# A change to a kernel

A Trainium2 kernel in Tile for eight cores. Each change is traced through the code before it is run; then its result is given, and at the end why.

## The inputs

From the reference program:

~~~python
kernel_name = 'mk_hybrid_d1_jaxref_r8_1fccc2'
~~~

The reference program's inputs, by name, type and shape, before any split over the cores:

~~~text
L0_attn_a_x: bfloat16 [8, 512, 128]
L0_attn_a_W_qkv: bfloat16 [128, 3072]
L0_attn_a_RF: bfloat16 [16, 64, 64]
L0_attn_a_W_out: bfloat16 [1024, 128]
L0_attn_a_b_out: bfloat16 [128]
L0_attn_b_w_qkvb: bfloat16 [3088, 128]
L0_attn_b_w_o: bfloat16 [128, 1024]
L0_attn_b_ln_g: bfloat16 [128]
L0_attn_b_ln_b: bfloat16 [128]
L0_ffn_Wr: bfloat16 [128, 8]
L0_ffn_W1: bfloat16 [8, 128, 512]
L0_ffn_W2: bfloat16 [8, 512, 128]
~~~

## The kernel

This version passes the check below. Lines that stand in the diff are not repeated here, as marked.

~~~python
import ml_dtypes
import numpy as np
from concourse import mybir
BF = mybir.dt.bfloat16
F32 = mybir.dt.float32
ACT = mybir.ActivationFunctionType
ALU = mybir.AluOpType
AX = mybir.AxisListType
RG = [list(range(8))]
def input_shard_spec():
    return {"L0_attn_a_x": (("core_a", "core_b", "hbm"), None, None)}
def _constants():
    p = np.arange(128)
    g, m, s = p // 32, (p // 8) % 4, p % 8
    c = {}
    c["ident"] = np.eye(128)
    same = m[:, None] == np.arange(4)[None, :]
    t = np.arange(8)
# ... lines 19 to 33 stand in the diff
        selE[2 * hp + p // 64, hp, p] = 1
    c["selE"] = selE.reshape(128, -1)
    selK = np.zeros((128, 8, 16))
    for hp in range(8):
# ... lines 38 to 43 stand in the diff
        o += v.shape[1]
    return np.concatenate([v.astype(np.float32) for v in c.values()], 1).astype(ml_dtypes.bfloat16), off
class _K:
    def __init__(self, tc, ins, outs, pools):
# ... lines 48 to 56 stand in the diff
        return self.ps.tile([128, 512], F32, name=name, tag="small", bufs=2)
    def evac(self, out, in_, relu=False, eng=None):
        nc = self.nc
        if eng is None:
            eng = ("a", "v")[self.turn % 2]
            self.turn += 1
        if eng == "a":
            nc.scalar.activation(out, in_, ACT.Relu if relu else ACT.Copy)
        elif relu:
# ... lines 66 to 84 stand in the diff
        nc, ins, cp = self.nc, self.ins, self.cp
        cst, off = _constants()
# ... lines 87 to 93 stand in the diff
        wqkv = ins["L0_attn_a_W_qkv"]
        self.wa = cp.tile([128, 3072], BF, name="wa")
        for j in range(3):
            nc.sync.dma_start(out=self.wa[:, j * 1024 : (j + 1) * 1024], in_=wqkv[:, j * 1024 : (j + 1) * 1024])
        self.rf = cp.tile([128, 8, 128], BF, name="rf")
        nc.gpsimd.memset(self.rf[:], 0.0)
        rfv = ins["L0_attn_a_RF"].rearrange("(hp two) d r -> two d hp r", two=2)
        for par in range(2):
            nc.scalar.dma_start(out=self.rf[par * 64 : par * 64 + 64, :, par * 64 : par * 64 + 64], in_=rfv[par])
        a, b = off["selT"]
        nc.scalar.dma_start(out=C[:, b:], in_=tab[:, b:])
        self.wo_a = cp.tile([128, 8, 128], BF, name="wo_a")
        nc.sync.dma_start(out=self.wo_a[:], in_=ins["L0_attn_a_W_out"].rearrange("(k p) d -> p k d", p=128))
        self.b_a = cp.tile([1, 128], BF, name="b_a")
        nc.sync.dma_start(out=self.b_a[:], in_=ins["L0_attn_a_b_out"].rearrange("(o d) -> o d", o=1))
        self.wr = cp.tile([128, 8], BF, name="wr")
        nc.sync.dma_start(out=self.wr[:], in_=ins["L0_ffn_Wr"][:, :])
        self.wr32 = cp.tile([128, 8], F32, name="wr32")
        self.w1 = cp.tile([128, 8, 512], BF, name="w1")
        self.w2 = cp.tile([128, 8, 4, 128], BF, name="w2")
        w1v = ins["L0_ffn_W1"].rearrange("e d f -> d e f")
        w2v = ins["L0_ffn_W2"].rearrange("e (k p) d -> p e k d", p=128)
        for j in range(4):
            nc.sync.dma_start(out=self.w1[:, 2 * j : 2 * j + 2], in_=w1v[:, 2 * j : 2 * j + 2])
            nc.sync.dma_start(out=self.w2[:, 2 * j : 2 * j + 2], in_=w2v[:, 2 * j : 2 * j + 2])
        wb = ins["L0_attn_b_w_qkvb"].rearrange("(hp two c) d -> two c hp d", two=2, c=193)
        self.wbn = cp.tile([128, 3, 8, 128], BF, name="wbn")
        for k in range(3):
            for par in range(2):
                nc.sync.dma_start(out=self.wbn[par * 64 : par * 64 + 64, k], in_=wb[par, k * 64 : k * 64 + 64])
        self.wbb = cp.tile([16, 128], BF, name="wbb")
        nc.sync.dma_start(out=self.wbb[:], in_=ins["L0_attn_b_w_qkvb"].rearrange("(h c) d -> c h d", c=193)[192])
        self.won = cp.tile([128, 8, 128], BF, name="won")
        nc.sync.dma_start(out=self.won[:], in_=ins["L0_attn_b_w_o"].rearrange("d (k c) -> d k c", c=128))
        nc.sync.dma_start(out=C[:, s0:b], in_=tab[:, s0:b])
        self.lgb = cp.tile([128, 2, 128], BF, name="lgb")
        for j, k in enumerate(("L0_attn_b_ln_g", "L0_attn_b_ln_b")):
# ... lines 131 to 136 stand in the diff
        nc.vector.tensor_copy(self.wr32[:], self.wr[:])
    def transposes(self, dst, srcs, relu=False):
        for j in range(0, len(srcs), 8):
            n = min(8, len(srcs) - j)
            pt = self.big()
            for k in range(n):
                self.nc.tensor.matmul(pt[:, k // 4, (k % 4) * 128 : (k % 4 + 1) * 128], srcs[j + k], self.c["ident"], start=True, stop=True)
# ... lines 144 to 165 stand in the diff
        self.transposes(wT, [self.wa[:, j * 128 : (j + 1) * 128] for j in range(16)])
        self.wf = self.cp.tile([128, 16, 128], BF, name="wf")
        for half in range(2):
            pt = self.big()
            for k in range(8):
                nc.tensor.matmul(pt[:, k // 4, (k % 4) * 128 : (k % 4 + 1) * 128], wT[:, half * 8 + k, :], self.rf[:, k, :], start=True, stop=True)
            self.evac(self.wf[:, half * 8 : half * 8 + 8, :], pt[:].rearrange("p a (b c) -> p (a b) c", c=128))
    def prep_b(self):
        nc = self.nc
        self.wbT = self.cp.tile([128, 24, 128], BF, name="wbT")
        self.transposes(self.wbT, [self.wbn[:, k, hp, :] for k in range(3) for hp in range(8)])
        self.wobT = self.cp.tile([128, 8, 128], BF, name="wobT")
        self.transposes(self.wobT, [self.won[:, k, :] for k in range(8)])
        pt = self.small()
        nc.tensor.matmul(pt[:, :16], self.wbb[:], self.c["ident"][:16, :16], start=True, stop=True)
        self.wbetaT = self.cp.tile([128, 16], BF, name="wbetaT")
# ... lines 182 to 189 stand in the diff
        wf = self.wf[:].rearrange("p a b -> p (a b)")
        for i in range(4):
            lhs = hT[:, i * 128 : (i + 1) * 128]
# ... lines 193 to 208 stand in the diff
                nc.tensor.matmul(ksp[:, hp : hp + 1], phik[:, i, hp * 128 : (hp + 1) * 128], c["ones"][:, :1], start=(i == 0), stop=(i == 3))
        kvp = self.big()
        for hp in range(8):
            for i in range(4):
                sl = slice(hp * 128, (hp + 1) * 128)
                nc.tensor.matmul(kvp[:, hp // 4, (hp % 4) * 128 : (hp % 4 + 1) * 128], v[:, i, sl], phik[:, i, sl], start=(i == 0), stop=(i == 3))
        ksbd = self.sb([128, 8, 16], BF, "ksbd")
        ks = self.sb([128, 8], F32, "ks")
        nc.vector.tensor_copy(ks[:], ksp[:, :8])
        nc.vector.tensor_tensor(ksbd[:], c["selK"].rearrange("p (a b) -> p a b", b=16), ks[:].unsqueeze(2).to_broadcast([128, 8, 16]), ALU.mult)
        kvT = self.sb([128, 8, 128], BF, "kvT")
        nc.vector.tensor_tensor(kvT[:], kvp[:].rearrange("p a (b c) -> p (a b) c", c=128), c["bd2"].unsqueeze(1).to_broadcast([128, 8, 128]), ALU.mult)
        np_ = self.small()
        for hp in range(8):
            nc.tensor.matmul(np_[:16, :], ksbd[:, hp, :], phiq[:, hp, :], start=(hp == 0), stop=(hp == 7))
        kwp = self.big()
        for hp in range(8):
# ... lines 226 to 234 stand in the diff
        for hp in range(0, 8, 2):
            pb = self.big()
# ... lines 237 to 359 stand in the diff
                for g in range(4):
                    t0 = i * 128 + g * 32
                    nc.tensor.matmul(
                        pg[g * 32 : g * 32 + 32, par, hp * 64 : hp * 64 + 64],
                        kq[par * 64 : par * 64 + 64, hp, 0, t0 : t0 + 32],
                        kq[par * 64 : par * 64 + 64, hp, :, t0 : t0 + 32],
                        start=True, stop=True, skip_group_check=True,
                    )
            gr = sb([128, 8, 2, 64], BF, "gr", bufs=2)
            nc.scalar.copy(gr[:].rearrange("p a b c -> p b a c"), pg[:].rearrange("p b (a c) -> p b a c", c=64))
            gr3 = gr[:].rearrange("p a b c -> p (a b) c")
            nc.vector.tensor_tensor(gr3, gr3, gm, ALU.mult)
# ... lines 372 to 508 stand in the diff
        tc.tile_pool(name="wk", bufs=1) as wk,
        tc.psum_pool(name="ps", bufs=1) as ps,
    ):
# ... lines 512 to 533 stand in the diff
~~~

## The check

Each version is built for the chip and then run in the instruction-level simulator with its race detector on. The run must end, and the outputs must be finite and agree with the reference within bounds. A version can fail by a data race, a semaphore race, a deadlock, NaN or inf, wrong values, a read of memory that it has not written, or a refusal by the build. The simulator fills memory that was never written with NaN and refuses most reads of bytes that still belong to an earlier tile. Tile gives a tile its slot at its first write; tiles of one tag take their slots in the order in which the code first writes them, while other ready work may be reordered; a deadlock over slots is found when the kernel is built.

## Change 1, to the kernel above

~~~diff
--- before.py
+++ after.py
@@ -19,15 +19,15 @@
     lt = s[:, None] < t[None, :]
     le = s[:, None] <= t[None, :]
     c["gmask"] = np.stack([same[:, :, None] & lt[:, None, :], same[:, :, None] & le[:, None, :]], 1).reshape(128, 64)
-    c["bmask"] = same
+    c["bmask"] = np.repeat(same, 8, 1)
     c["bones"] = (p[:, None] // 64) == np.arange(2)[None, :]
     c["bd2"] = (p[:, None] // 64) == (p[None, :] // 64)
-    sel = np.zeros((128, 8, 112))
-    sel[p, p % 8, 48 + p // 8] = 1
+    sel = np.zeros((128, 8, 48))
+    sel[p, p % 8, 16 + p // 8] = 1
     c["sel"] = sel.reshape(128, -1)
-    selT = np.zeros((2, 64, 4, 8, 128))
-    for i in range(4):
-        selT[:, i * 16 + p // 8, i, p % 8, p] = 1
+    selT = np.zeros((4, 2, 16, 2, 8, 128))
+    for i in range(2):
+        selT[:, i, p // 8, i, p % 8, p] = 1
     c["selT"] = selT.reshape(128, -1)
     selE = np.zeros((128, 8, 128))
     for hp in range(8):
@@ -38,6 +38,10 @@
         selK[p, hp, 2 * hp + p // 64] = 1
     c["selK"] = selK.reshape(128, -1)
     c["ones"] = np.ones((128, 128))
+    sel8 = np.zeros((128, 8, 128))
+    for e in range(8):
+        sel8[e, e, :] = 1
+    c["sel8"] = sel8.reshape(128, -1)
     off, o = {}, 0
     for k, v in c.items():
         off[k] = (o, o + v.shape[1])
@@ -48,9 +52,11 @@
         self.tc, self.nc, self.ins, self.out = tc, tc.nc, ins, outs[0]
         self.cp, self.wk, self.ps = pools
         self.turn = 0
-    SHARED = {"phik": "T1", "vb": "T1", "va": "T2", "lo": "T2", "phiq": "T3", "dw": "T3", "pqs": "T4", "kq": "T4"}
+    SHARED = {"phik": "T1", "kq": "T1", "va": "T2", "vb": "T2", "phiq": "T3", "lo": "T3", "pqs": "T4", "he": "T4"}
+    PAIR = ("T1", "T2", "T3", "T4")
     def sb(self, shape, dt, name, bufs=1, pool=None):
-        return (pool or self.wk).tile(shape, dt, name=name, tag=self.SHARED.get(name, name), bufs=bufs)
+        tag = self.SHARED.get(name, name)
+        return (pool or self.wk).tile(shape, dt, name=name, tag=tag, bufs=2 if tag in self.PAIR else bufs)
     def big(self, name="big"):
         return self.ps.tile([128, 2, 512], F32, name=name, tag="big", bufs=3)
     def small(self, name="small"):
@@ -66,19 +72,20 @@
             nc.vector.tensor_scalar_max(out, in_, 0.0)
         else:
             nc.vector.tensor_copy(out, in_)
-    def layernorm(self, src, name, eps=1e-5):
-        nc = self.nc
-        st = self.sb([128, 4, 6], F32, "ln_st")
-        mv = self.sb([128, 4, 2], F32, "ln_mv")
-        rs = self.sb([128, 4], F32, "ln_rs")
-        h = self.sb([128, 4, 128], F32, name)
-        for i in range(4):
+    def layernorm(self, src, name):
+        nc = self.nc
+        n = src.shape[1]
+        st = self.sb([128, n, 6], F32, "ln_st%d" % n, bufs=2)
+        mv = self.sb([128, n, 2], F32, "ln_mv%d" % n, bufs=2)
+        rs = self.sb([128, n], F32, "ln_rs%d" % n, bufs=2)
+        h = self.sb([128, n, 128], F32, name, bufs=2)
+        for i in range(n):
             nc.vector.bn_stats(st[:, i, :], src[:, i, :])
-        for i in range(4):
+        for i in range(n):
             nc.vector.bn_aggr(mv[:, i, :], st[:, i, :])
         nc.scalar.activation(rs[:], mv[:, :, 1], ACT.Ln, bias=self.eps[:])
         nc.scalar.activation(rs[:], rs[:], ACT.Exp, scale=-0.5)
-        for i in range(4):
+        for i in range(n):
             nc.vector.tensor_scalar(h[:, i, :], src[:, i, :], mv[:, i, 0:1], rs[:, i : i + 1], ALU.subtract, ALU.mult)
         return h
     def load(self):
@@ -87,7 +94,9 @@
         tab = nc.inline_tensor(cst, name="consts")
         C = cp.tile([128, cst.shape[1]], BF, name="C")
         self.x0 = cp.tile([128, 4, 128], BF, name="x0")
-        nc.sync.dma_start(out=self.x0[:], in_=ins["L0_attn_a_x"][0].rearrange("(i p) d -> p i d", p=128))
+        xv = ins["L0_attn_a_x"][0].rearrange("(j i q) d -> j q i d", j=8, i=4)
+        for j in range(8):
+            (nc.sync, nc.scalar)[j % 2].dma_start(out=self.x0[j * 16 : j * 16 + 16], in_=xv[j])
         s0 = off["sel"][0]
         nc.scalar.dma_start(out=C[:, :s0], in_=tab[:, :s0])
         self.c = {k: C[:, a:b] for k, (a, b) in off.items()}
@@ -131,6 +140,8 @@
             nc.gpsimd.dma_start(out=self.lgb[:, j, :], in_=ins[k].rearrange("(o d) -> o d", o=1).to_broadcast([128, 128]))
         self.eps = cp.tile([128, 1], F32, name="eps")
         nc.vector.memset(self.eps[:], 1e-5)
+        self.stab = cp.tile([16, 1], F32, name="stab")
+        nc.vector.memset(self.stab[:], 1e-6)
         nc.scalar.preload_act_table_set("natural_log_exp_and_others")
         self.id32 = cp.tile([128, 128], F32, name="id32")
         nc.vector.tensor_copy(self.id32[:], self.c["ident"])
@@ -144,22 +155,20 @@
             self.evac(dst[:, j : j + n, :], pt[:].rearrange("p a (b c) -> p (a b) c", c=128)[:, :n, :])
     def h_transposed(self, h32, name, f32_name=None, perm=False):
         nc = self.nc
+        n = h32.shape[1]
         pt = self.small()
-        for i in range(4):
+        for i in range(n):
             nc.tensor.matmul(pt[:, i * 128 : (i + 1) * 128], h32[:, i, :], self.id32[:], start=True, stop=True)
-        res = []
-        if name:
-            hT = self.sb([128, 512], BF, name)
-            if perm:
-                nc.scalar.copy(hT[:].rearrange("p (n t) -> p t n", t=8), pt[:].rearrange("p (t n) -> p t n", t=8))
-            else:
-                nc.scalar.copy(hT[:], pt[:])
-            res.append(hT)
+        hT = self.sb([128, n * 128], BF, name, bufs=2)
+        if perm:
+            nc.scalar.copy(hT[:].rearrange("p (i q t) -> p i t q", t=8, i=n), pt[:, : n * 128].rearrange("p (i t q) -> p i t q", t=8, i=n))
+        else:
+            nc.scalar.copy(hT[:], pt[:, : n * 128])
         if f32_name:
-            hT32 = self.sb([128, 512], F32, f32_name)
-            nc.vector.tensor_copy(hT32[:], pt[:])
-            res.append(hT32)
-        return res
+            hT32 = self.sb([128, n * 128], F32, f32_name, bufs=2)
+            nc.vector.tensor_copy(hT32[:], pt[:, : n * 128])
+            return hT, hT32
+        return (hT,)
     def prep_a(self):
         nc = self.nc
         wT = self.cp.tile([128, 16, 128], BF, name="waT")
@@ -182,8 +191,8 @@
         nc.vector.tensor_copy(self.wbetaT[:], pt[:, :16])
     def attn_a(self):
         nc, c = self.nc, self.c
-        h = self.layernorm(self.x0, "h32")
-        (hT,) = self.h_transposed(h, "hT")
+        h = self.layernorm(self.x0, "h32a")
+        (hT,) = self.h_transposed(h, "hTa")
         phik = self.sb([128, 4, 1024], BF, "phik")
         v = self.sb([128, 4, 1024], BF, "va")
         phiq = self.sb([128, 8, 512], BF, "phiq")
@@ -193,16 +202,16 @@
             pk = self.big()
             for j in range(2):
                 nc.tensor.matmul(pk[:, j], lhs, wf[:, 1024 + j * 512 : 1536 + j * 512], start=True, stop=True)
-            self.evac(phik[:, i, :], pk[:].rearrange("p a b -> p (a b)"), relu=True)
+            self.evac(phik[:, i, :], pk[:].rearrange("p a b -> p (a b)"), relu=True, eng="aava"[i])
             pv = self.big()
             for j in range(2):
                 nc.tensor.matmul(pv[:, j], lhs, self.wa[:, 2048 + j * 512 : 2560 + j * 512], start=True, stop=True)
-            self.evac(v[:, i, :], pv[:].rearrange("p a b -> p (a b)"))
+            self.evac(v[:, i, :], pv[:].rearrange("p a b -> p (a b)"), eng="vaav"[i])
         for hp in range(0, 8, 2):
             pq = self.big()
             for j in range(2):
                 nc.tensor.matmul(pq[:, j], wf[:, (hp + j) * 128 : (hp + j + 1) * 128], hT[:], start=True, stop=True)
-            self.evac(phiq[:, hp : hp + 2, :], pq[:], relu=True)
+            self.evac(phiq[:, hp : hp + 2, :], pq[:], relu=True, eng="ava"[hp // 2 % 3])
         ksp = self.small()
         for hp in range(8):
             for i in range(4):
@@ -226,9 +235,8 @@
             nc.tensor.matmul(kwp[:, hp // 4, (hp % 4) * 128 : (hp % 4 + 1) * 128], kvT[:, hp, :], self.wo_a[:, hp, :], start=True, stop=True)
         rn = self.sb([16, 512], BF, "rn")
         rn32 = self.sb([16, 512], F32, "rn32")
-        nc.vector.tensor_scalar_add(rn32[:], np_[:16, :], 1e-6)
-        with nc.allow_low_precision("bf16 normaliser"):
-            nc.vector.reciprocal(rn[:], rn32[:])
+        nc.scalar.activation(rn32[:], np_[:16, :], ACT.Ln, bias=self.stab[:])
+        nc.scalar.activation(rn[:], rn32[:], ACT.Exp, scale=-1.0)
         kvw = self.sb([128, 8, 128], BF, "kvw")
         nc.scalar.copy(kvw[:], kwp[:].rearrange("p a (b c) -> p (a b) c", c=128))
         pqs = self.sb([128, 8, 512], BF, "pqs")
@@ -237,123 +245,140 @@
             for j in range(2):
                 nc.tensor.matmul(pb[:, j], c["selE"].rearrange("p (a b) -> p a b", b=128)[:16, hp + j, :], rn[:], start=True, stop=True)
             nc.vector.tensor_tensor(pqs[:, hp : hp + 2, :], pb[:], phiq[:, hp : hp + 2, :], ALU.mult)
-        po = self.small()
-        for i in range(4):
-            o = po[:, i * 128 : (i + 1) * 128]
-            nc.tensor.matmul(o, c["ones"][:1, :], self.b_a[:], start=True, stop=False)
-            for hp in range(8):
-                nc.tensor.matmul(o, pqs[:, hp, i * 128 : (i + 1) * 128], kvw[:, hp, :], start=False, stop=(hp == 7))
-        x1 = self.sb([128, 4, 128], F32, "x1")
-        nc.vector.tensor_tensor(x1[:], po[:].rearrange("p (i d) -> p i d", d=128), self.x0[:], ALU.add)
-        return x1
-    def ffn(self, x, add_xT):
+        xs = []
+        for half in range(2):
+            po = self.small()
+            for i in range(2):
+                o = po[:, i * 128 : (i + 1) * 128]
+                tok = slice((half * 2 + i) * 128, (half * 2 + i + 1) * 128)
+                nc.tensor.matmul(o, c["ones"][:1, :], self.b_a[:], start=True, stop=False)
+                for hp in range(8):
+                    nc.tensor.matmul(o, pqs[:, hp, tok], kvw[:, hp, :], start=False, stop=(hp == 7))
+            x1 = self.sb([128, 2, 128], F32, "x1", bufs=2)
+            nc.vector.tensor_tensor(x1[:], po[:, :256].rearrange("p (i d) -> p i d", d=128), self.x0[:, half * 2 : half * 2 + 2], ALU.add)
+            xs.append(x1)
+        return xs
+    def router(self, hT32):
+        nc = self.nc
+        lp = self.small()
+        for i in range(2):
+            nc.tensor.matmul(lp[:, i * 8 : i * 8 + 8], hT32[:, i * 128 : (i + 1) * 128], self.wr32[:], start=True, stop=True)
+        lg = self.sb([128, 2, 8], F32, "lg", bufs=2)
+        nc.vector.tensor_copy(lg[:], lp[:, :16].rearrange("p (i e) -> p i e", e=8))
+        m8 = self.sb([128, 2, 8], F32, "m8", bufs=2)
+        for i in range(2):
+            nc.vector.max(m8[:, i, :], lg[:, i, :])
+        bc = lambda a: a.to_broadcast([128, 2, 8])
+        mk = self.sb([128, 2, 8], F32, "mk", bufs=2)
+        nc.vector.tensor_tensor(mk[:], lg[:], bc(m8[:, :, 1:2]), ALU.is_ge)
+        nc.vector.tensor_tensor(lg[:], lg[:], bc(m8[:, :, 0:1]), ALU.subtract)
+        ee = self.sb([128, 2, 8], F32, "ee", bufs=2)
+        nc.scalar.activation(ee[:], lg[:], ACT.Exp)
+        nc.vector.tensor_tensor(ee[:], ee[:], mk[:], ALU.mult)
+        sm = self.sb([128, 2], F32, "sm", bufs=2)
+        nc.vector.reduce_sum(sm[:], ee[:], AX.X)
+        nc.vector.reciprocal(sm[:], sm[:])
+        w = self.sb([128, 2, 8], F32, "w", bufs=2)
+        nc.vector.tensor_tensor(w[:], ee[:], bc(sm[:].unsqueeze(2)), ALU.mult)
+        return w
+    def ffn(self, x, combine):
         nc, c = self.nc, self.c
         h = self.layernorm(x, "h32")
-        hb = self.sb([128, 4, 128], BF, "hb")
-        nc.scalar.copy(hb[:], h[:])
-        (hT32,) = self.h_transposed(h, None, "hT32")
-        lp = self.small()
-        for i in range(4):
-            nc.tensor.matmul(lp[:, i * 8 : i * 8 + 8], hT32[:, i * 128 : (i + 1) * 128], self.wr32[:], start=True, stop=True)
-        lg = self.sb([128, 4, 8], F32, "lg")
-        nc.vector.tensor_copy(lg[:], lp[:, :32].rearrange("p (i e) -> p i e", e=8))
-        m8 = self.sb([128, 4, 8], F32, "m8")
-        for i in range(4):
-            nc.vector.max(m8[:, i, :], lg[:, i, :])
-        bc = lambda a: a.to_broadcast([128, 4, 8])
-        mk = self.sb([128, 4, 8], F32, "mk")
-        nc.vector.tensor_tensor(mk[:], lg[:], bc(m8[:, :, 1:2]), ALU.is_ge)
-        nc.vector.tensor_tensor(lg[:], lg[:], bc(m8[:, :, 0:1]), ALU.subtract)
-        ee = self.sb([128, 4, 8], F32, "ee")
-        nc.scalar.activation(ee[:], lg[:], ACT.Exp)
-        nc.vector.tensor_tensor(ee[:], ee[:], mk[:], ALU.mult)
-        sm = self.sb([128, 4], F32, "sm")
-        nc.vector.reduce_sum(sm[:], ee[:], AX.X)
-        nc.vector.reciprocal(sm[:], sm[:])
-        w = self.sb([128, 4, 8], F32, "w")
-        nc.vector.tensor_tensor(w[:], ee[:], bc(sm[:].unsqueeze(2)), ALU.mult)
-        dw = self.sb([128, 8, 4, 128], BF, "dw")
-        acc = self.small("acc")
-        if add_xT:
-            for i in range(4):
-                nc.tensor.matmul(acc[:, i * 128 : (i + 1) * 128], x[:, i, :], self.id32[:], start=(i == 0), stop=False, skip_group_check=True)
-        first = not add_xT
-        he = None
+        hT, hT32 = self.h_transposed(h, "hTf", "hT32")
+        w = self.router(hT32)
+        po = None
+        if not combine:
+            tp = self.small()
+            for i in range(2):
+                nc.tensor.matmul(tp[:8, i * 128 : (i + 1) * 128], w[:, i, :], self.id32[:], start=True, stop=True)
+            wT = self.sb([8, 256], BF, "wT", bufs=2)
+            nc.scalar.copy(wT[:], tp[:8, :256])
+            he = self.sb([128, 8, 256], BF, "he", bufs=2)
+            wb = self.sb([128, 8, 256], BF, "wb", bufs=2)
+            s8 = c["sel8"].rearrange("p (e c) -> p e c", e=8)
+            for q in range(2):
+                pb = self.big()
+                for k in range(4):
+                    nc.tensor.matmul(pb[:, k // 2, (k % 2) * 256 : (k % 2) * 256 + 256], s8[:8, q * 4 + k, :], wT[:], start=True, stop=True)
+                wq = wb[:, q * 4 : q * 4 + 4, :]
+                nc.scalar.copy(wq, pb[:].rearrange("p a (b c) -> p (a b) c", c=256))
+                nc.vector.tensor_tensor(he[:, q * 4 : q * 4 + 4, :], wq, hT[:].unsqueeze(1).to_broadcast([128, 4, 256]), ALU.mult)
+            po = self.small("po")
+        acc = x
         for e in range(8):
-            for i in range(4):
-                eng = nc.gpsimd if i == 3 else nc.vector
-                eng.tensor_scalar_mul(dw[:, e, i, :], c["ident"], w[:, i, e : e + 1])
-        for e in range(8):
-            if e % 2 == 0:
-                ph = self.big()
-                for k in range(2):
-                    for i in range(4):
-                        nc.tensor.matmul(ph[:, k, i * 128 : (i + 1) * 128], hb[:, i, :], dw[:, e + k, i, :], start=True, stop=True)
-                he = self.sb([128, 2, 512], BF, "he", bufs=2)
-                self.evac(he[:], ph[:])
-            hid = self.sb([128, 4, 512], BF, "hid", bufs=3)
-            for f in range(0, 4, 2):
-                pf = self.big()
-                for k in range(2):
-                    nc.tensor.matmul(pf[:, k], self.w1[:, e, (f + k) * 128 : (f + k + 1) * 128], he[:, e % 2, :], start=True, stop=True)
-                self.evac(hid[:, f : f + 2, :], pf[:], relu=True)
+            rhs = hT[:] if combine else he[:, e, :]
+            pf = self.big()
             for f in range(4):
-                nc.tensor.matmul(acc[:], self.w2[:, e, f, :], hid[:, f, :], start=first, stop=(e == 7 and f == 3), skip_group_check=True)
-                first = False
-        return acc
-    def exchange(self, x2T):
+                nc.tensor.matmul(pf[:, f // 2, (f % 2) * 256 : (f % 2) * 256 + 256], self.w1[:, e, f * 128 : (f + 1) * 128], rhs, start=True, stop=True)
+            hid = self.sb([128, 4, 256], BF, "hid", bufs=3)
+            self.evac(hid[:], pf[:].rearrange("p a (b c) -> p (a b) c", c=256), relu=True, eng="a" if combine else "aav"[e % 3])
+            if combine:
+                po = self.small("po")
+            for i in range(2):
+                for f in range(4):
+                    nc.tensor.matmul(
+                        po[:, i * 128 : (i + 1) * 128], hid[:, f, i * 128 : (i + 1) * 128], self.w2[:, e, f, :],
+                        start=(i == 0 and f == 0 and (combine or e == 0)), stop=(f == 3 and (combine or e == 7)), skip_group_check=True,
+                    )
+            if combine:
+                new = self.sb([128, 2, 128], F32, "facc", bufs=2)
+                for i in range(2):
+                    nc.vector.scalar_tensor_tensor(new[:, i, :], po[:, i * 128 : (i + 1) * 128], w[:, i, e : e + 1], acc[:, i, :], ALU.mult, ALU.add)
+                acc = new
+        if combine:
+            return acc
+        return po
+    def add(self, po, x, dt, name):
+        o = self.sb([128, 2, 128], dt, name, bufs=2)
+        self.nc.vector.tensor_tensor(o[:], po[:, :256].rearrange("p (i d) -> p i d", d=128), x[:], ALU.add)
+        return o
+    def exchange(self, x2):
         from concourse.kernels.custom_comms.mesh import tile_mesh_alltoall_device
-        rx = self.cp.tile([128, 8, 64], F32, name="rx")
-        tile_mesh_alltoall_device(self.tc, rx[:], x2T[:].rearrange("p (s n) -> p s n", s=8), replica_groups=RG)
-        nc = self.nc
-        pt = self.small()
-        rv = rx[:].rearrange("p t n -> p (t n)")
-        for i in range(4):
-            nc.tensor.matmul(pt[:, i * 128 : (i + 1) * 128], rv[:, i * 128 : (i + 1) * 128], self.id32[:], start=True, stop=True)
-        x2 = self.sb([128, 4, 128], F32, "x2")
-        nc.vector.tensor_copy(x2[:], pt[:].rearrange("p (i d) -> p i d", d=128))
-        return x2
+        rx = self.sb([128, 2, 128], F32, "rx", bufs=2)
+        tile_mesh_alltoall_device(self.tc, rx[:], x2[:], "R (S q) i d -> S (R q) i d", replica_groups=RG)
+        return rx
     def attn_b(self, x2):
         nc, c, sb = self.nc, self.c, self.sb
         h = self.layernorm(x2, "hB32")
-        (hT,) = self.h_transposed(h, "hT", perm=True)
-        kq = sb([128, 8, 2, 512], BF, "kq")
-        for hp in range(8):
+        (hT,) = self.h_transposed(h, "hTb", perm=True)
+        kq = sb([128, 8, 2, 256], BF, "kq", bufs=2)
+        for hp in range(0, 8, 2):
             pq = self.big()
-            nc.tensor.matmul(pq[:, 0], self.wbT[:, 8 + hp, :], hT[:], start=True, stop=True)
-            nc.tensor.matmul(pq[:, 1], self.wbT[:, hp, :], hT[:], start=True, stop=True)
+            for j in range(2):
+                nc.tensor.matmul(pq[:, j, 0:256], self.wbT[:, 8 + hp + j, :], hT[:], start=True, stop=True)
+                nc.tensor.matmul(pq[:, j, 256:512], self.wbT[:, hp + j, :], hT[:], start=True, stop=True)
             ex = sb([128, 2, 512], BF, "ex", bufs=2)
             nc.scalar.activation(ex[:], pq[:], ACT.Exp)
-            nc.gpsimd.tensor_scalar_min(ex[:], ex[:], 1.0)
-            nc.vector.scalar_tensor_tensor(kq[:, hp], pq[:], 0.0, ex[:], ALU.max, ALU.add)
-        v = sb([128, 4, 1024], BF, "vb")
+            nc.vector.tensor_scalar_min(ex[:], ex[:], 1.0)
+            nc.vector.scalar_tensor_tensor(kq[:, hp : hp + 2].rearrange("p a k t -> p a (k t)"), pq[:], 0.0, ex[:], ALU.max, ALU.add)
+        v = sb([128, 2, 1024], BF, "vb", bufs=2)
         wv = self.wbT[:, 16:24, :].rearrange("p a b -> p (a b)")
         sp = self.small()
-        for i in range(4):
+        for i in range(2):
             lhs = hT[:, i * 128 : (i + 1) * 128]
             pv = self.big()
             for j in range(2):
                 nc.tensor.matmul(pv[:, j], lhs, wv[:, j * 512 : (j + 1) * 512], start=True, stop=True)
             self.evac(v[:, i, :], pv[:].rearrange("p a b -> p (a b)"), eng="a")
             nc.tensor.matmul(sp[:, i * 16 : i * 16 + 16], lhs, self.wbetaT[:], start=True, stop=True)
-        cg = sb([128, 4, 2, 152], BF, "cg")
-        th = sb([128, 4, 16], F32, "th")
-        nc.vector.tensor_scalar(th[:], sp[:, :64].rearrange("p (i h) -> p i h", h=16), -1.0, 80.0, ALU.mult, ALU.min)
+        cg = sb([128, 2, 4, 76], BF, "cg", bufs=2)
+        th = sb([128, 2, 16], F32, "th", bufs=2)
+        nc.vector.tensor_scalar(th[:], sp[:, :32].rearrange("p (i h) -> p i h", h=16), -1.0, 80.0, ALU.mult, ALU.min)
         nc.scalar.activation(th[:], th[:], ACT.Exp)
         nc.vector.tensor_scalar_add(th[:], th[:], 1.0)
         with nc.allow_low_precision("bf16 gate"):
-            nc.vector.reciprocal(cg[:, :, :, 128:136], th[:].rearrange("p i (a b) -> p i a b", b=8))
+            nc.vector.reciprocal(cg[:, :, :, 64:68], th[:].rearrange("p i (a b) -> p i a b", b=4))
         s2 = self.small()
-        for i in range(4):
+        for i in range(2):
             for hp in range(8):
                 for k in range(2):
                     o = ((i * 2 + k) * 8 + hp) * 2
                     nc.tensor.matmul(s2[:, o : o + 2], kq[:, hp, k, i * 128 : (i + 1) * 128], c["bones"], start=True, stop=True)
-        s2v = s2[:, :128].rearrange("p (i k a b) -> p i k a b", i=4, k=2, a=2)
+        s2v = s2[:, :64].rearrange("p (i k a b) -> p i k a b", i=2, k=2, a=4)
         for k in range(2):
-            nc.vector.tensor_copy(cg[:, :, :, 136 + 8 * k : 144 + 8 * k], s2v[:, :, k])
+            nc.vector.tensor_copy(cg[:, :, :, 68 + 4 * k : 72 + 4 * k], s2v[:, :, k])
         gm = c["gmask"].unsqueeze(1).to_broadcast([128, 16, 64])
-        for i in range(4):
+        for i in range(2):
             pg = self.big()
             for hd in range(16):
                 par, hp = hd % 2, hd // 2
@@ -372,137 +397,123 @@
             g4 = gr[:].rearrange("p a b (k m t) -> p (a b k) m t", k=2, m=4)
             a1 = sb([128, 32, 2, 8], BF, "a1", bufs=2)
             nc.vector.tensor_tensor(a1[:], g4[:, :, 0:2, :], g4[:, :, 2:4, :], ALU.add)
-            dst = cg[:, i, :, 0:128].rearrange("p a (b t) -> p a b t", t=8)
-            a1v = a1[:].rearrange("p (a b) m t -> p a b m t", a=2)
-            for hh in range(2):
-                nc.vector.tensor_tensor(dst[:, hh], a1v[:, hh, :, 0, :], a1v[:, hh, :, 1, :], ALU.add)
-        sel = c["sel"].rearrange("p (s c) -> p s c", c=112)
-        G = sb([128, 8, 152], F32, "G")
-        for q in range(2):
-            pz = self.big()
-            for s in range(4):
-                for hh in range(2):
-                    for i in range(4):
-                        nc.tensor.matmul(
-                            pz[hh * 64 : hh * 64 + 64, s // 2, (s % 2) * 256 : (s % 2) * 256 + 152],
-                            sel[:, 4 * q + s, 48 - 16 * i : 112 - 16 * i], cg[:, i, hh, :],
-                            start=(i == 0), stop=(i == 3), skip_group_check=True,
-                        )
-            self.evac(G[:, 4 * q : 4 * q + 4, :], pz[:].rearrange("p a (b c) -> p (a b) c", c=256)[:, :, :152])
-        KQ = G[:, :, 0:128].rearrange("p s (h k t) -> p s h k t", h=8, k=2)
-        be, Sk, Sq = (G[:, :, 128 + 8 * j : 136 + 8 * j] for j in range(3))
-        iS = sb([128, 8, 8], F32, "iS")
+            dst = cg[:, i, :, 0:64].rearrange("p a (b t) -> p a b t", t=8)
+            a1v = a1[:].rearrange("p (a b) m t -> p a b m t", a=4)
+            for m in range(4):
+                nc.vector.tensor_tensor(dst[:, m], a1v[:, m, :, 0, :], a1v[:, m, :, 1, :], ALU.add)
+        sel = c["sel"].rearrange("p (s c) -> p s c", c=48)
+        G = sb([128, 8, 76], F32, "G", bufs=2)
+        pz = self.big()
+        for s in range(8):
+            for i in range(2):
+                for hq in range(4):
+                    o = pz[hq * 32 : hq * 32 + 32, s // 4, (s % 4) * 128 : (s % 4) * 128 + 76]
+                    nc.tensor.matmul(o, sel[:, s, 16 - 16 * i : 48 - 16 * i], cg[:, i, hq, :], start=(i == 0), stop=(i == 1), skip_group_check=True)
+        nc.scalar.copy(
+            G[:, :, 0:64].rearrange("p s (k t h) -> p s h k t", k=2, t=8).rearrange("p s h k t -> p s h (k t)"),
+            pz[:].rearrange("p a (b c) -> p (a b) c", c=128)[:, :, 0:64].rearrange("p s (h b) -> p s h b", h=4),
+        )
+        nc.vector.tensor_copy(G[:, :, 64:76], pz[:].rearrange("p a (b c) -> p (a b) c", c=128)[:, :, 64:76])
+        KQ = G[:, :, 0:64].rearrange("p s (k t h) -> p s k t h", k=2, t=8)
+        be, Sk, Sq = (G[:, :, 64 + 4 * j : 68 + 4 * j] for j in range(3))
+        iS = sb([128, 8, 4], F32, "iS", bufs=2)
         nc.vector.reciprocal(iS[:], Sk)
-        P = sb([128, 8, 8, 16], F32, "P")
-        nc.vector.tensor_tensor(P[:], G[:, :, 0:128].rearrange("p s (h b) -> p s h b", h=8), iS[:].unsqueeze(3).to_broadcast([128, 8, 8, 16]), ALU.mult)
-        D = sb([128, 8, 16], F32, "D")
-        nc.vector.reduce_sum(D[:], P[:].rearrange("p s h b -> p h b s"), AX.X)
-        D4 = D[:].rearrange("p h (k t) -> p k t h", k=2)
-        kd = sb([128, 8, 8], F32, "kd")
-        nc.vector.tensor_tensor(kd[:], D4[:, 0], iS[:], ALU.mult)
+        P = sb([128, 8, 16, 4], F32, "P", bufs=2)
+        nc.vector.tensor_tensor(P[:], G[:, :, 0:64].rearrange("p s (b h) -> p s b h", h=4), iS[:].unsqueeze(2).to_broadcast([128, 8, 16, 4]), ALU.mult)
+        D = sb([128, 2, 8, 4], F32, "D", bufs=2)
+        nc.vector.reduce_sum(D[:].rearrange("p k t h -> p (k t h)"), P[:].rearrange("p s b h -> p (b h) s"), AX.X)
+        t3 = lambda name: sb([128, 8, 4], F32, name, bufs=2)
+        kd, gg, al, ag, dn = (t3(n) for n in ("kd", "gg", "al", "ag", "dn"))
+        nc.vector.tensor_tensor(kd[:], D[:, 0], iS[:], ALU.mult)
         nc.vector.memset(kd[:, 0, :], 1.0)
-        gg = sb([128, 8, 8], F32, "gg")
         nc.vector.tensor_scalar_add(gg[:], kd[:], 1e-5)
         nc.vector.reciprocal(gg[:], gg[:])
         nc.vector.tensor_tensor(gg[:], gg[:], iS[:], ALU.mult)
-        al = sb([128, 8, 8], F32, "al")
         nc.vector.tensor_tensor(al[:], be, kd[:], ALU.mult)
         nc.vector.tensor_tensor(al[:], al[:], gg[:], ALU.mult)
-        ag = sb([128, 8, 8], F32, "ag")
         nc.vector.tensor_tensor(ag[:], al[:], gg[:], ALU.mult)
-        dn = sb([128, 8, 8], F32, "dn")
-        nc.vector.scalar_tensor_tensor(dn[:], Sq, 1e-5, D4[:, 1], ALU.mult, ALU.add)
+        nc.vector.scalar_tensor_tensor(dn[:], Sq, 1e-5, D[:, 1], ALU.mult, ALU.add)
         nc.vector.reciprocal(dn[:], dn[:])
         nc.vector.tensor_scalar_mul(dn[:], dn[:], 0.125)
-        N = sb([128, 8, 8, 8], F32, "N")
-        nc.vector.tensor_tensor(N[:], KQ[:, :, :, 0, :].rearrange("p s h t -> p t s h"), ag[:].unsqueeze(2).to_broadcast([128, 8, 8, 8]), ALU.mult)
-        Q = sb([128, 8, 8, 8], F32, "Q")
-        nc.gpsimd.tensor_tensor(Q[:], KQ[:, :, :, 1, :].rearrange("p s h t -> p t s h"), dn[:].unsqueeze(2).to_broadcast([128, 8, 8, 8]), ALU.mult)
-        R = sb([128, 8, 8, 8], F32, "R")
+        N = sb([128, 8, 8, 4], F32, "N", bufs=2)
+        nc.vector.tensor_tensor(N[:], KQ[:, :, 0].rearrange("p s t h -> p t s h"), ag[:].unsqueeze(2).to_broadcast([128, 8, 8, 4]), ALU.mult)
+        Q = sb([128, 8, 8, 4], F32, "Q", bufs=2)
+        nc.gpsimd.tensor_tensor(Q[:], KQ[:, :, 1].rearrange("p s t h -> p t s h"), dn[:].unsqueeze(2).to_broadcast([128, 8, 8, 4]), ALU.mult)
+        R = sb([128, 8, 8, 4], F32, "R", bufs=2)
         nc.gpsimd.memset(R[:], 0.0)
-        M = sb([128, 8, 8, 8], BF, "M")
+        M = sb([128, 8, 8, 4], BF, "M", bufs=2)
         nc.gpsimd.memset(M[:], 0.0)
+        nc.vector.tensor_copy(R[:].rearrange("p s r h -> p (s r) h")[:, 0:64:9, :], al[:])
         for t in range(8):
-            nc.vector.tensor_copy(R[:, t, t, :], al[:, t, :])
             if t:
-                tm = sb([128, 7, 7, 8], F32, "tm", bufs=2)
+                tm = sb([128, 7, 7, 4], F32, "tm", bufs=2)
                 o = tm[:, :t, :t, :]
-                nc.vector.tensor_tensor(o, R[:, :t, :t, :], N[:, t, :t, :].unsqueeze(2).to_broadcast([128, t, t, 8]), ALU.mult)
+                nc.vector.tensor_tensor(o, R[:, :t, :t, :], N[:, t, :t, :].unsqueeze(2).to_broadcast([128, t, t, 4]), ALU.mult)
                 nc.vector.tensor_reduce(R[:, t, :t, :], o.rearrange("p s r h -> p r h s"), AX.X, ALU.add, negate=True)
-            tq = sb([128, 8, 8, 8], F32, "tq", bufs=2)
+            tq = sb([128, 8, 8, 4], F32, "tq", bufs=2)
             o = tq[:, : t + 1, : t + 1, :]
-            nc.gpsimd.tensor_tensor(o, R[:, : t + 1, : t + 1, :], Q[:, t, : t + 1, :].unsqueeze(2).to_broadcast([128, t + 1, t + 1, 8]), ALU.mult)
+            nc.gpsimd.tensor_tensor(o, R[:, : t + 1, : t + 1, :], Q[:, t, : t + 1, :].unsqueeze(2).to_broadcast([128, t + 1, t + 1, 4]), ALU.mult)
             with nc.allow_low_precision("bf16 operator"):
-                nc.vector.tensor_reduce(M[:, : t + 1, :, t], o.rearrange("p s r h -> p r h s"), AX.X, ALU.add)
-        selT = c["selT"].rearrange("p (i r c) -> p i r c", i=4, r=8)
-        pm = self.big()
-        for hh in range(2):
-            for i in range(4):
-                for r in range(8):
-                    nc.tensor.matmul(
-                        pm[:, hh, i * 64 : i * 64 + 64],
-                        selT[hh * 64 : hh * 64 + 64, i, r, :], M[hh * 64 : hh * 64 + 64, r].rearrange("p h t -> p (h t)"),
-                        start=(r == 0), stop=(r == 7), skip_group_check=True,
-                    )
-        mc = sb([128, 2, 32, 8], BF, "mc")
-        nc.scalar.copy(mc[:].rearrange("p a b t -> p a (b t)"), pm[:, :, 0:256])
-        mb = sb([128, 64, 4, 8], BF, "mb")
+                nc.vector.tensor_reduce(M[:, : t + 1, t, :], o.rearrange("p s r h -> p r h s"), AX.X, ALU.add)
+        selT = c["selT"].rearrange("p (i r c) -> p i r c", i=2, r=8)
+        mc = sb([128, 4, 2, 32], BF, "mc", bufs=2)
+        for q in range(2):
+            pm = self.big()
+            for r in range(8):
+                for i in range(2):
+                    for k in range(2):
+                        hq = q * 2 + k
+                        rows = slice(hq * 32, hq * 32 + 32)
+                        nc.tensor.matmul(pm[:, k, i * 32 : i * 32 + 32], selT[rows, i, r, :], M[rows, r].rearrange("p t h -> p h t"), start=(r == 0 and i == 0), stop=(r == 7), skip_group_check=True)
+            nc.scalar.copy(mc[:, q * 2 : q * 2 + 2].rearrange("p a i t -> p a (i t)"), pm[:, :, 0:64])
+        mb = sb([128, 32, 4, 8], BF, "mb", bufs=2)
         nc.vector.tensor_tensor(
-            mb[:], mc[:].rearrange("p a b t -> p (a b) t").unsqueeze(2).to_broadcast([128, 64, 4, 8]),
-            c["bmask"].unsqueeze(1).unsqueeze(3).to_broadcast([128, 64, 4, 8]), ALU.mult,
+            mb[:], mc[:].rearrange("p a i (h t) -> p (a i h) t", t=8).unsqueeze(2).to_broadcast([128, 32, 4, 8]),
+            c["bmask"].rearrange("p (m t) -> p m t", t=8).unsqueeze(1).to_broadcast([128, 32, 4, 8]), ALU.mult,
         )
-        mbv = mb[:].rearrange("p (a i h) m t -> p a i h (m t)", a=2, i=4)
-        lo = sb([128, 8, 512], BF, "lo")
-        lov = lo[:].rearrange("p h (t i g m) -> p h i g m t", t=8, i=4, g=4)
-        for q in range(2):
-            for g2 in range(2):
-                pl = self.big()
-                for g in range(2):
-                    gg_ = g2 * 2 + g
-                    for hp in range(4):
+        mbv = mb[:].rearrange("p (a i h) m t -> p a i h m t", a=4, i=2)
+        lo = sb([128, 8, 2, 8, 16], BF, "lo", bufs=2)
+        lov = lo[:].rearrange("p h i t (g m) -> p (h i) t g m", g=4)
+        for g2 in range(2):
+            pl = self.big()
+            for hp in range(8):
+                for i in range(2):
+                    for g in range(2):
                         for par in range(2):
-                            hh_, h8 = q, hp * 2 + par
-                            h_ = q * 8 + h8
-                            for i in range(4):
-                                nc.tensor.matmul(
-                                    pl[par * 64 : par * 64 + 64, g, (hp * 4 + i) * 32 : (hp * 4 + i + 1) * 32],
-                                    v[gg_ * 32 : gg_ * 32 + 32, i, h_ * 64 : h_ * 64 + 64],
-                                    mbv[gg_ * 32 : gg_ * 32 + 32, hh_, i, h8, :],
-                                    start=True, stop=True, skip_group_check=True,
-                                )
-                for g in range(2):
-                    for hp in range(4):
-                        self.evac(lov[:, q * 4 + hp, :, g2 * 2 + g], pl[:, g, hp * 128 : hp * 128 + 128].rearrange("p (i m t) -> p i m t", i=4, m=4))
+                            hd = hp * 2 + par
+                            rows = slice((g2 * 2 + g) * 32, (g2 * 2 + g) * 32 + 32)
+                            u = (hp * 2 + i) * 32
+                            nc.tensor.matmul(
+                                pl[par * 64 : par * 64 + 64, g, u : u + 32].rearrange("p (t m) -> p m t", m=4),
+                                v[rows, i, hd * 64 : hd * 64 + 64], mbv[rows, hd // 4, i, hd % 4],
+                                start=True, stop=True, skip_group_check=True,
+                            )
+            for g in range(2):
+                self.evac(lov[:, :, :, g2 * 2 + g, :], pl[:, g].rearrange("p (u t m) -> p u t m", t=8, m=4), eng="av"[g])
         ap_ = self.small()
-        for i in range(4):
+        for i in range(2):
             for hp in range(8):
-                nc.tensor.matmul(ap_[:, i * 128 : (i + 1) * 128], lo[:, hp, i * 128 : (i + 1) * 128], self.wobT[:, hp, :], start=(hp == 0), stop=(hp == 7))
-        y = sb([128, 4, 128], F32, "y")
-        nc.vector.tensor_tensor(y[:], ap_[:].rearrange("p (i d) -> p i d", d=128), h[:], ALU.add)
-        yn = self.layernorm(y, "h32")
-        g_b, b_b = (self.lgb[:, j, :].unsqueeze(1).to_broadcast([128, 4, 128]) for j in range(2))
-        nc.gpsimd.tensor_tensor(x2[:], x2[:], b_b, ALU.add)
-        x3 = sb([128, 4, 128], F32, "x3")
+                nc.tensor.matmul(ap_[:, i * 128 : (i + 1) * 128], lo[:, hp, i].rearrange("p t q -> p (t q)"), self.wobT[:, hp, :], start=(hp == 0), stop=(hp == 7))
+        y = sb([128, 2, 128], F32, "y", bufs=2)
+        nc.vector.tensor_tensor(y[:], ap_[:, :256].rearrange("p (i d) -> p i d", d=128), h[:], ALU.add)
+        yn = self.layernorm(y, "yn")
+        g_b, b_b = (self.lgb[:, j, :].unsqueeze(1).to_broadcast([128, 2, 128]) for j in range(2))
+        xb = sb([128, 2, 128], F32, "xb", bufs=2)
+        nc.gpsimd.tensor_tensor(xb[:], x2[:], b_b, ALU.add)
+        x3 = sb([128, 2, 128], F32, "x3", bufs=2)
         nc.vector.tensor_tensor(x3[:], yn[:], g_b, ALU.mult)
-        nc.vector.tensor_tensor(x3[:], x3[:], x2[:], ALU.add)
+        nc.vector.tensor_tensor(x3[:], x3[:], xb[:], ALU.add)
         return x3
-    def finish(self, acc, x3):
+    def finish(self, x4, half):
         from concourse.kernels.custom_comms.mesh import tile_mesh_allgather_device
         nc = self.nc
-        oT = self.sb([128, 512], F32, "oT")
-        nc.vector.tensor_copy(oT[:], acc[:])
-        pt = self.small()
-        for i in range(4):
-            nc.tensor.matmul(pt[:, i * 128 : (i + 1) * 128], oT[:, i * 128 : (i + 1) * 128], self.id32[:], start=True, stop=True)
-        x4 = self.sb([128, 512], BF, "x4")
-        nc.vector.tensor_tensor(x4[:], pt[:], x3[:].rearrange("p i d -> p (i d)"), ALU.add)
-        al = self.cp.tile([128, 8, 512], BF, name="allx")
-        tile_mesh_allgather_device(self.tc, al[:], x4[:], "R p f -> S p R f", replica_groups=RG)
-        ov = self.out.rearrange("(i t) (r n) d -> i t n r d", t=2, r=8)
+        al = self.sb([128, 8, 256], BF, "allx", bufs=2)
+        tile_mesh_allgather_device(self.tc, al[:], x4[:].rearrange("p i d -> p (i d)"), "R p f -> S p R f", replica_groups=RG)
+        ov = self.out.rearrange("t (r i q) d -> i t q r d", r=8, i=4)
         av = al[:].rearrange("p r (i d) -> p r i d", d=128)
-        for i in range(4):
-            for t in range(2):
-                (nc.sync, nc.scalar)[t].dma_start(out=ov[i, t], in_=av[t * 64 : t * 64 + 64, :, i, :])
+        for i in range(2):
+            for t in range(8):
+                (nc.sync, nc.scalar)[t % 2].dma_start(out=ov[half * 2 + i, t], in_=av[t * 16 : t * 16 + 16, :, i, :])
 def kernel(tc, ins, outs, stage=None):
     with (
         tc.tile_pool(name="cp", bufs=1) as cp,
@@ -512,22 +523,24 @@
         k = _K(tc, ins, outs, (cp, wk, ps))
         k.load()
         k.prep_a()
-        x1 = k.attn_a()
+        xs = k.attn_a()
         if stage == "x1":
-            return _dump(k, x1)
-        acc = k.ffn(x1, True)
+            return _dump(k, xs)
+        x2 = [None, None]
+        x2[0] = k.exchange(k.ffn(xs[0], True))
         k.prep_b()
-        x2T = k.cp.tile([128, 512], F32, name="x2T")
-        tc.nc.vector.tensor_copy(x2T[:], acc[:])
-        x2 = k.exchange(x2T)
+        po = k.ffn(xs[1], False)
+        x2[1] = k.exchange(k.add(po, xs[1], F32, "x2s"))
         if stage == "x2":
             return _dump(k, x2)
-        x3 = k.attn_b(x2)
+        x3 = [k.attn_b(x2[h]) for h in range(2)]
         if stage == "x3":
             return _dump(k, x3)
-        acc = k.ffn(x3, False)
-        k.finish(acc, x3)
+        for h in range(2):
+            po = k.ffn(x3[h], False)
+            k.finish(k.add(po, x3[h], BF, "x4"), h)
 def _dump(k, x):
     xb = k.sb([128, 4, 128], BF, "dump")
-    k.nc.vector.tensor_copy(xb[:], x[:])
+    for h in range(2):
+        k.nc.vector.tensor_copy(xb[:, 2 * h : 2 * h + 2], x[h][:])
     k.nc.sync.dma_start(out=k.out[0].rearrange("(i p) d -> p i d", p=128), in_=xb[:])
~~~

### Trace

**Step 1. The diff in order.**
- Constants: bmask 4 to 32 columns, sel 112 to 48 wide, selT 4096 to 2048 columns, new sel8 (1024).
- `SHARED`/`PAIR`: tags T1 to T4 re-paired, each with `bufs=2`.
- layernorm, h_transposed: n taken from the shape, `bufs=2`.
- load: x0 in eight DMAs, new `stab`.
- attn_a: fixed evac engines, Ln/Exp reciprocal, two half outputs.
- ffn: router split out; combine path with `facc`, other path with `wb`, `he`.
- exchange: `rx` in wk, partition pattern.
- attn_b: half-size tiles, nearly all `bufs=2`; four head groups.
- finish/kernel: `allx` in wk, two halves.

**Step 2. Constants.** For sel, `16 - 16 * i : 48 - 16 * i` puts the one at column p//8 for i=0 and at 16+p//8 for i=1, so a G row is hq*32+i*16+q. selT rows are (hq, i, q), the same order. sel8 follows selT, and `C[:, b:]` loads everything after selT, so its bytes have a writer.

**Step 3. Token layout.** x0 partition j*16+q, block i, holds token j*64+i*16+q. The exchange pattern sends partitions S*16.. to rank S at R*16.., so the rx partition is t*16+q. perm turns that into q*8+t, which fits `s = p % 8`. lo is read as (t q), which restores t*16+q, and the output view `t (r i q) d` agrees. How the mesh helper takes the pattern is not shown; nothing printed contradicts it.

**Step 4. PSUM groups.** Does pm mix row tiles in one bank? hq = q*2+k writes bank k of its own tile, so there is one row tile per bank. Its start comes at r=0, i=0 only; i=1 finds clear bits and overwrites, and r=1..7 add. In pz, for each s, quadrant hq gets i=0 then i=1 before the next s starts, so no group is cut by a clear. In po, start falls on i=0, f=0 of the first expert (of every expert in the combine path), and i=1 overwrites on clear bits as the Trainium skill's PSUM page describes. Banks used are 3*2+2=8.

**Step 5. Slots.** T1 order is phik, kq, kq: the third waits for phik, whose last reader is in attn_a. T4 is pqs, he, he, he; each he ends with its own ffn. facc at e=2 takes the e=0 slot, last read at e=1. small: the accumulating po is alone until `add`. No cycle appears.

**Step 6. Solve loop.** `[:, 0:64:9, :]` gives indices 0, 9, .., 63, the eight diagonal entries. At t=1, R[1,0] comes from R[0,0]*N[1,0]; at t=7 tm uses its full 7x7. M's output [t+1, 4] matches the reduce. Values agree with the old recurrence.

**Step 7. Does SBUF still hold it all?** Doubling many tags is the open question. Bytes per partition, wk first.
- T1 to T4: the largest tile of each is 8192 (phik 4*1024*2; va, phiq and pqs alike). With two slots: 4*2*8192 = 65536.
- Layernorm, transposes and residuals, two slots each: h32a 4096, hTa 2048, h32 2048, hTf 1024, hT32 2048, hB32 2048, hTb 1024, yn 2048, y 2048, xb 2048, x3 2048, x1 2048, x2s 2048, facc 2048, rx 2048, x4 1024, allx 8192. Sum 39936.
- ffn and attn_b: hid 3*2048=6144, wb 8192, wT 1024, ex 4096, cg 2432, gr 4096, a1 2048, G 4864, P 4096, N, Q and R 6144, M 1024, mc 1024, mb 4096, tm 1568, tq 2048. Sum 52896.
- attn_a singles: kvT 2048, kvw 2048, rn 1024, rn32 2048, ksbd 256, ks 32. Sum 7456.

These make 165824, without the small statistics tiles (about 3 KB more).

**Step 8. The cp pool.** C columns: 128+64+32+2+128+384+2048+1024+128+128+1024 = 5090, so 10180 bytes. The rest, without the small eps and stab: x0 1024, wa 6144, rf 2048, wo_a 2048, b_a 256, wr and wr32 48, w1 8192, w2 8192, wbn 6144, wbb 256, won 2048, lgb 512, id32 512, waT 4096, wf 4096, wbT 6144, wobT 2048, wbetaT 32. With C this is 64020.

**Step 9. Total against the limit.** 165824+64020 = 229844 bytes before small tiles and padding. The Trainium skill's SBUF page gives 224 KiB active and about 208 KiB usable per partition after the descriptor scratch, which is 212992. The excess is at least 16852 bytes. Even the whole 224 KiB, 229376, is exceeded by 468, and the small tiles widen that: lg, m8, mk, ee and w take 640, D 512, iS, kd, gg, al, ag and dn 1536.

**Step 10. Is the counting method sound?** The same sum for the old version: T tags 8192*3+16384 = 40960; activations 19456; ffn and attn_b tiles 57536; singles 7456; cp with the old C (6598 columns, 13196), allx, rx and x2T about 79300; small tiles about 2 KB. That is about 207000, under 212992, in line with its passing. Could lifetimes let tags overlap? In this kernel sharing happens only between tiles of one tag, which is why `SHARED` exists; each other tag keeps its own `bufs` slots, and both pools are open together over the whole kernel. The left-out lines could only add tiles to the printed ones.

**Step 11. Remaining places.** The Ln bias `stab` is [16,1] for 16 rows and is set by memset in load. The scalar and vector reads of pz share banks, and Tile orders those. K=8 for sel8 starts at partition 0. All close.

**Step 12. Weighing.** Layout, accumulation groups and slot order hold on the printed lines. The space sum fails on every schedule, at allocation, before anything runs. The forecast is that the build refuses the kernel for lack of SBUF, with `bufs=2 if tag in self.PAIR` and the doubled attn_b and ffn tiles as the cause.

Verdict before the run: the build refuses it (chance of passing: 10 in 100).

### Result

The version was refused by the build.

~~~text
ValueError: Not enough space for pool "wk" with 165.46875 kb per partition, max_allocated=0 in MemoryType.SB. There was 145.21875 kb per partition left
Pool allocated at kernel.py:562
~~~

## Trying a fix

Steps 7 to 9 found this. Pool "wk" asks for 165.46875 KiB (169440 bytes), near step 7's 165824 plus small tiles; 145.21875 KiB (148704 bytes) is left beside `cp`. The repair must remove 20736 bytes, by sharing slots whose lifetimes are disjoint and dropping slots used once.

~~~diff
--- before.py
+++ after.py
@@ -53,5 +53,5 @@
         self.cp, self.wk, self.ps = pools
         self.turn = 0
-    SHARED = {"phik": "T1", "kq": "T1", "va": "T2", "vb": "T2", "phiq": "T3", "lo": "T3", "pqs": "T4", "he": "T4"}
+    SHARED = {"phik": "T1", "kq": "T1", "va": "T2", "vb": "T2", "wb": "T2", "phiq": "T3", "gr": "T3", "lo": "T3", "pqs": "T4", "he": "T4", "ex": "T4", "mb": "T4"}
     PAIR = ("T1", "T2", "T3", "T4")
     def sb(self, shape, dt, name, bufs=1, pool=None):
@@ -79,5 +79,5 @@
         mv = self.sb([128, n, 2], F32, "ln_mv%d" % n, bufs=2)
         rs = self.sb([128, n], F32, "ln_rs%d" % n, bufs=2)
-        h = self.sb([128, n, 128], F32, name, bufs=2)
+        h = self.sb([128, n, 128], F32, name, bufs=2 if n == 2 else 1)
         for i in range(n):
             nc.vector.bn_stats(st[:, i, :], src[:, i, :])
@@ -160,5 +160,5 @@
         for i in range(n):
             nc.tensor.matmul(pt[:, i * 128 : (i + 1) * 128], h32[:, i, :], self.id32[:], start=True, stop=True)
-        hT = self.sb([128, n * 128], BF, name, bufs=2)
+        hT = self.sb([128, n * 128], BF, name, bufs=2 if n == 2 else 1)
         if perm:
             nc.scalar.copy(hT[:].rearrange("p (i q t) -> p i t q", t=8, i=n), pt[:, : n * 128].rearrange("p (i t q) -> p i t q", t=8, i=n))
~~~

Sharing removes 8192 bytes for wb and 4096 each for mb, ex and gr; the unused second slots of h32a and hTa free 2048 and 1024. That is 23552 bytes, 2816 more than needed. In program order at most two tiles of a tag are live, so no slot wait should close a cycle. The halves stay double-buffered. The remaining risk is a second fault that the space refusal hid, since nothing else of the change has yet run. Chance of passing: 74 in 100.

The patched version passed the check.

The run confirms that `wk` now fits and that sharing T2, T3 and T4 closes no cycle of slot waits; the patched version was not run on a chip. The patch cures the fault for the check. It gives up the separate slots of `wb`, `gr`, `ex` and `mb`, and so some freedom to overlap the halves. No run tested a hunk alone. `kvT` and `kvw`, 2048 bytes each, are another place to share.

## Why change 1 failed

Every tag keeps `bufs` slots, each as large as the tag's largest tile; this is Tile's rule. In T2 and T3 the new second slot therefore doubles an 8192-byte tile of attn_a, although `vb` and `lo` shrank to 4096. Before the change each tag in `SHARED` had one slot; the four tags took 40960 bytes against 65536 now, in a total of about 207800 bytes. The tiles that step 7 lists under ffn and attn_b did not grow together: most attn_b tiles were halved and given a second slot, and the group fell from 57536 to 52896 bytes. The group of activations rose from 19456 to 39936 bytes, of which 10240 are `rx` and `allx`, moved from `cp`.

On a chip. The build refuses this version, so no program exists and nothing reaches a chip.

The trace in hindsight. Steps 7 to 9 decided it, by the real cause. Step 12 is right about the slots of `PAIR` but wrong to blame the doubled attn_b and ffn tiles as a whole, since outside `PAIR` their group takes 4640 bytes less than before. One figure in step 10 is too low: the old version's small tiles are not about 2 KB but 3104 bytes (`th` 256, `D` 512, `iS` to `dn` 1536, router 656, statistics 144), so its total is about 207800, still under 212992. Small tiles and rounding to 32 bytes in both pools lift step 9's excess of 16852 to 20576 bytes, 160 less than the message's shortage; those 160 bytes belong to something not traced. The "about 3 KB more" of step 7 is 3392 bytes before rounding. The refusal settles the doubt of step 10 whether unlike tags might share space. Layout, the mesh pattern and the accumulation groups first ran in the patched version, whose pass bears out steps 3 and 4 as far as the check reaches.

To carry over. When a change raises `bufs` on a tag that several tiles share, multiply the slot count by the largest tile of that tag, not by the halved one the change was made for, then add the pools up in bytes, with slots rounded to 32.
